# A change to a kernel

A Trainium2 kernel in raw Bass. Each change is traced through the code before it is run; then its result is given, and at the end why.

## The inputs

From the reference program:

~~~python
kernel_name = 'mk_flamingo_gated_d4_seqx_r8_b2e90d'
~~~

The reference program's inputs, by name, type and shape:

~~~text
x: float32 [8, 128, 128]
ctx_1024: float32 [8, 77, 128]
g_xattn: float32 [4]
g_ffn: float32 [4]
L0_xattn_W: float32 [128, 128]
L0_xattn_b: float32 [128]
L0_ffn_clip_x: float32 [1]
L0_ffn_clip_down: float32 [1]
L0_ffn_w_gate: float32 [352, 128]
L0_ffn_w_up: float32 [352, 128]
L0_ffn_w_down: float32 [128, 352]
L1_xattn_Wq: float32 [128, 128]
L1_xattn_bq: float32 [128]
L1_xattn_Wk: float32 [128, 128]
L1_xattn_bk: float32 [128]
L1_xattn_Wv: float32 [128, 128]
L1_xattn_bv: float32 [128]
L1_xattn_Wo: float32 [128, 128]
L1_xattn_bo: float32 [128]
L1_ffn_w_gate: float32 [512, 128]
L1_ffn_w_up: float32 [512, 128]
L1_ffn_w_down: float32 [128, 512]
L2_xattn_w_sim: float32 [384]
L2_xattn_b_sim: float32 [1]
L2_xattn_W_qv: float32 [512, 128]
L2_xattn_b_qv: float32 [128]
L2_ffn_w_gate: float32 [352, 128]
L2_ffn_w_up: float32 [352, 128]
L2_ffn_w_down: float32 [128, 352]
L3_xattn_w_q: float32 [128, 128]
L3_xattn_w_k: float32 [128, 128]
L3_xattn_w_v: float32 [128, 128]
L3_xattn_w_o: float32 [128, 128]
L3_ffn_W_in: float32 [128, 512]
L3_ffn_b_in: float32 [512]
L3_ffn_W_out: float32 [512, 128]
L3_ffn_b_out: float32 [128]
~~~

## The kernel

This version passes the check below. Parts that the changes do not touch are left out, as marked.

~~~python
from contextlib import ExitStack
import concourse.bass as bass
from concourse import mybir
F32 = mybir.dt.float32
BF16 = mybir.dt.bfloat16
ALU = mybir.AluOpType
ACT = mybir.ActivationFunctionType
AX = mybir.AxisListType
P = 128
B = 8
HB = B // 2
HT = HB * P
S = 77
# ... lines 14 to 16 left out
ROUND = 12582912.0
# ... lines 18 to 30 left out
        self.units = B // unit_batches
        self.cols = self.per_quad * S
# ... lines 33 to 44 left out
H1 = Heads(8, 2)
H3 = Heads(16, 1)
UPDATES = [2, 2, H1.units, B, 2, 2, H3.units, 3]
XR = [sum(UPDATES[:l]) for l in range(9)]
ZTN = {0: 0, 2: 2, 4: 4, 5: 6, 6: 8}
# ... lines 50 to 54 left out
def flamingo_stack(nc, x, ctx_in, g_xattn, g_ffn,
# ... lines 56 to 59 left out
    with ExitStack() as ctx:
        def sb(name, shape, dt=F32):
            return ctx.enter_context(nc.sbuf_tensor(name, shape, dt))
        def bank(name, shape=(P, 512), dt=F32):
            return ctx.enter_context(nc.psum_tensor(name, list(shape), dt))
        X = sb("X", [P, B, P])
        Z = sb("Z", [P, B, P])
        ZT = sb("ZT", [P, B, P])
        ZQ = sb("ZQ", [P, B, P])
        ZCT = sb("ZCT", [P, B, P], BF16)
        TMP = sb("TMP", [P, B, P])
# ... lines 71 to 79 left out
        identb = sb("identb", [P, P], BF16)
        ones = sb("ones", [P, P])
        gates = sb("gates", [P, 8])
        tg = sb("tg", [P, 8])
        zero = sb("zero", [P, 1])
        rnd = sb("rnd", [P, 1])
        minus_rh = sb("minus_rh", [P, 1])
# ... lines 87 to 91 left out
        H = sb("H", [P, 4096])
# ... lines 93 to 97 left out
        CT = sb("CT", [P, B, S])
# ... lines 99 to 147 left out
        hmask3 = sb("hmask3", [P, H3.per_quad])
        KT1 = A2[:, 0 * B * S:1 * B * S].rearrange("p (b s) -> p b s", b=B)
        KB1 = sb("KB1", [P, B, H1.per_quad, S])
        KT3 = A2[:, 1 * B * S:2 * B * S].rearrange("p (b s) -> p b s", b=B)
        KB3 = sb("KB3", [P, B, H3.per_quad, S])
# ... lines 153 to 156 left out
        QT = TMP
# ... lines 158 to 165 left out
        WF1c = sb("WF1c", [P, 12, P], BF16)
        WF1T = sb("WF1T", [P, 12, P], BF16)
        wsum = sb("wsum", [P, 3])
        wmean = sb("wmean", [P, 3])
# ... lines 170 to 173 left out
        wneg = sb("wneg", [P, 2])
        wcap = sb("wcap", [P, 1])
# ... lines 176 to 182 left out
        td1 = sb("td1", [P, 1])
        w3col = sb("w3col", [P, 3])
        bsim = sb("bsim", [1, 1])
        R2T = sb("R2T", [P, B, S])
# ... lines 187 to 207 left out
        w2a, w2s, w2i, w2m = (t[:, 0:NW2] for t in (f4a, f4s, f4i, f4m))
        W2N, W2U, W2A = (H[:, k * NW2 * 16:(k + 1) * NW2 * 16] for k in range(3))
# ... lines 210 to 218 left out
        WINT = sb("WINT", [P, 4, P])
        wina = sb("wina", [P, 4])
        wins = sb("wins", [P, 4])
        wini = sb("wini", [P, 4])
        bin3 = sb("bin3", [P, 4])
        WOUT = sb("WOUT", [P, 4, P])
        WOUTd = sb("WOUTd", [P, 4, P])
        wouta = sb("wouta", [P, 4])
        wouts = sb("wouts", [P, 4])
        wouti = sb("wouti", [P, 4])
        bout = sb("bout", [1, P])
        tbo = sb("tbo", [P, P])
        SB4 = bank("SB4", (P, 4, 512))
        SBK = [SB4[:, i, :] for i in range(4)]
        TB = [bank(f"TB{i}") for i in range(2)]
# ... lines 234 to 239 stand in the diff
        s_a0_relu = signal("a0_relu")
# ... lines 241 to 260 left out
        s_ct = signal("ct")
# ... lines 262 to 292 left out
        s_h2t = signal("h2t")
# ... lines 294 to 301 left out
        s_kb3 = signal("kb3")
# ... lines 303 to 307 left out
        s_ld_a2 = signal("ld_a2")
# ... lines 309 to 313 left out
        s_ld_f3 = signal("ld_f3")
# ... lines 315 to 324 left out
        s_qt = signal("qt")
        s_qt_psum = signal("qt_psum")
        s_r2t = signal("r2t")
# ... lines 328 to 333 left out
        s_tbo = signal("tbo")
        s_tbo_psum = signal("tbo_psum")
# ... lines 336 to 353 left out
        s_wf1_code = signal("wf1_code")
        s_wf1_mean = signal("wf1_mean")
        s_wf1_psum = signal("wf1_psum")
        s_wf1_sum = signal("wf1_sum")
        s_wf1t = signal("wf1t")
# ... lines 359 to 363 left out
        s_wf2_abs = signal("wf2_abs")
        s_wf2_n = signal("wf2_n")
        s_winr = signal("winr")
        s_winr_psum = signal("winr_psum")
        s_win_scale = signal("win_scale")
        s_wf2_q = signal("wf2_q")
        s_wf2_scale = signal("wf2_scale")
# ... lines 371 to 379 left out
        s_zct0 = signal("zct0")
        s_zct3 = signal("zct3")
        s_zht = signal("zht")
        s_zt = signal("zt")
        s_zt_psum = signal("zt_psum")
# ... lines 385 to 458 left out
        def _(eng):
            v = nc.gpsimd
            steps = [0]
            def step(ins):
                steps[0] += 1
                ins.then_inc(s_pool_step, 1)
            def settle():
                eng.wait_ge(s_pool_step, steps[0])
# ... lines 467 to 477 left out
            v.tensor_copy(identb[:, :], ident[:, :]).then_inc(s_consts, 1)
# ... lines 479 to 493 left out
            def block_keys(hd, kt, kb, mask, name, after, batches=range(B)):
                eng.wait_ge(s_kt, after)
                for b in batches:
                    v.tensor_tensor(
               kb[:, b, :, :], kt[:, b, :].unsqueeze(1).to_broadcast([P, hd.per_quad, S]),
               mask[:, :].unsqueeze(2).to_broadcast([P, hd.per_quad, S]), ALU.mult).then_inc(name, 1)
            v.memset(WD2T[:, 2, :], 0.0).then_inc(s_pads, 1)
            v.memset(SP[:, :, :].rearrange("p u (b k) -> p (u b) k", b=2)[:, :, H1.width:H1.pad], 0.0).then_inc(s_pads, 1)
            v.memset(V1[:, :, :, H1.e:H1.e + 1], 1.0).then_inc(s_v_ones, 1)
            v.memset(V3[:, :, :, H3.e:H3.e + 1], 1.0).then_inc(s_v_ones, 1)
# ... lines 504 to 508 left out
            eng.wait_ge(s_zct0, 2)
# ... lines 510 to 512 left out
            def add_bias(row, gate, normalised):
                step(v.tensor_tensor(row[:, :], row[:, :], tg[:, gate:gate + 1].to_broadcast([P, P]), ALU.mult))
                settle()
                eng.wait_ge(s_z_ready, normalised)
                v.tensor_tensor(X[:, :, :], X[:, :, :], row[:, :].unsqueeze(1).to_broadcast([P, B, P]),
                                ALU.add).then_inc(s_x_biased, 1)
            eng.wait_ge(s_ld_a1, 128)
            eng.wait_ge(s_gates_act, 1)
            add_bias(bo1, 1, 6 * HB)
            def blocks(t):
# ... lines 523 to 531 stand in the diff
            step(v.tensor_tensor(W2U, W2A, W2N, ALU.add))
            settle()
            step(v.tensor_tensor(W2N, W2A, W2U, ALU.subtract))
            settle()
            v.tensor_tensor(WF2[:, :, :], blocks(W2N), spread(w2m), ALU.mult).then_inc(s_wf2_q, 1)
            eng.wait_ge(s_win_scale, 2)
            win, wout = (t[:, :, :].rearrange("p c d -> p (c d)") for t in (WIN, WOUT))
            step(v.tensor_tensor(WIN[:, :, :], WINT[:, :, :], wini[:, :].unsqueeze(2).to_broadcast([P, 4, P]), ALU.mult))
            step(v.tensor_tensor(WOUT[:, :, :], WOUT[:, :, :], wouti[:, :].unsqueeze(2).to_broadcast([P, 4, P]),
                                 ALU.mult))
            settle()
            for op in (ALU.add, ALU.subtract):
                for t in (win, wout):
                    step(v.tensor_tensor(t, t, rnd[:, :].to_broadcast([P, 4 * P]), op))
# ... lines 546 to 552 stand in the diff
            v.memset(H2P[0][:, :, I0:384], 0.0).then_inc(s_pads, 1)
            rsqrt(4, 0)
# ... lines 555 to 582 left out
            eng.wait_ge(s_tbo, 1)
            v.tensor_tensor(XB[:, :, :], X[:, :, :],
                            tbo[:, :].unsqueeze(1).to_broadcast([P, B, P]), ALU.add).then_inc(s_xb, 1)
        @block.scalar
        def _(eng):
            act = nc.scalar.activation
            def evac(dst, src, name):
                act(dst, src, ACT.Copy).then_inc(name, 1)
# ... lines 591 to 599 left out
            eng.wait_ge(s_zt_psum, 1)
            evac(ZT[:, 0:HB, :], OB[0][:, :].rearrange("p (b d) -> p b d", d=P), s_zt)
            eng.wait_ge(s_ld_b0, 32)
            for g in range(2):
                eng.wait_ge(s_tq_psum, g + 1)
                act(TQT[:, g * HB:(g + 1) * HB, :],
                    SBK[1 + g][:, 0:HB * S].rearrange("p (b s) -> p b s", s=S),
                    ACT.Identity, bias=b0col[:, 0:1]).then_inc(s_tqt, 1)
            def half(t, g):
                return t[:, g * HB:(g + 1) * HB, :]
            def cols(bank_, n=P, count=HB):
                return bank_[:, 0:count * n].rearrange("p (b d) -> p b d", d=n)
            def z_transposed(l, g):
                eng.wait_ge(s_zt_psum, ZTN[l] + g + 1)
                evac(half(ZT, g), cols(TB[g]), s_zt)
            eng.wait_ge(s_zt_psum, 2)
            evac(half(ZT, 1), cols(OB[1]), s_zt)
            def exponentials(g):
                eng.wait_ge(s_s_sub, g + 1)
                act(half(PR, g), half(PR, g), ACT.Exp).then_inc(s_s_exp, 1)
# ... lines 620 to 631 left out
            act(tg[:, :], gates[:, :], ACT.Tanh).then_inc(s_gates_act, 1)
            act(clip_e[:, :], clips[:, :], ACT.Exp, scale=-1.0).then_inc(s_gates_act, 1)
# ... lines 634 to 641 left out
            for k in range(3):
                act(WF1r[:, 512 * k:512 * (k + 1)], WF1[:, 4 * k:4 * k + 4, :].rearrange("p c d -> p (c d)"),
                    ACT.Abs, accum_out=wsum[:, k:k + 1]).then_inc(s_wf1_sum, 1)
            eng.wait_ge(s_w3t_psum, 1)
            evac(W3T[:, :, :], cols(TB[0]), s_w3t)
            for g, src in enumerate((TB[1], SBK[3])):
                eng.wait_ge(s_ct2_psum, g + 1)
                act(CR[:, g * HB:(g + 1) * HB, :],
                    src[0:1, 0:HB * S].rearrange("p (b s) -> p b s", s=S),
                    ACT.Identity, bias=bsim[0:1, 0:1]).then_inc(s_cr, 1)
# ... lines 652 to 666 left out
            for g in range(2):
                eng.wait_ge(s_kt_psum, g + 1)
                act(half(KT1, g), SBK[g][:, 0:HB * S].rearrange("p (b s) -> p b s", s=S),
                    ACT.Identity, bias=bk1[:, 0:1]).then_inc(s_kt, 1)
            z_transposed_for_codes(0)
            eng.wait_ge(s_wf1_scale, 1)
            for k in range(3):
                act(WF1r[:, 512 * k:512 * (k + 1)], WF1[:, 4 * k:4 * k + 4, :].rearrange("p c d -> p (c d)"),
                    ACT.Copy, scale=wscale[:, k:k + 1], bias=ROUND).then_inc(s_wf1_sum, 1)
# ... lines 676 to 680 left out
            act(bq1s[:, :], bq1[:, :], ACT.Copy, scale=float(H1.e) ** -0.5).then_inc(s_act_step, 1)
            for n in range(6):
# ... lines 683 to 687 left out
                act(SG[0:r, n * HT:(n + 1) * HT], SBK[2 * (n % 2)][0:r, :],
                    ACT.Silu, scale=gs0[0:r, c:c + 1]).then_inc(s_silu, 1)
            eng.wait_ge(s_v_psum, 3)
            evac(V3[:, 0:HB, :, 0:H3.e].rearrange("p b h e -> p (b h) e"),
                 OB[1][0:S, :].rearrange("p (k e) -> p k e", e=H3.e), s_v)
            eng.wait_ge(s_wf1_round, 1)
            act(WF1c[:, :, :].rearrange("p c d -> p (c d)"), WF1r[:, 0:1536], ACT.Copy,
                bias=-ROUND).then_inc(s_wf1_code, 1)
            for n in range(6):
                r = I0C[n % 3]
                if n == 1:
                    eng.wait_ge(s_winr_psum, 1)
                    evac(WINT[:, :, :], cols(SBK[0]), s_winr)
# ... lines 701 to 706 stand in the diff
            eng.wait_ge(s_v_psum, 4)
            evac(V3[:, HB:B, :, 0:H3.e].rearrange("p b h e -> p (b h) e"),
                 SBK[3][0:S, :].rearrange("p (k e) -> p k e", e=H3.e), s_v)
# ... lines 710 to 735 stand in the diff
                        for i in range(2):
# ... lines 737 to 742 stand in the diff
                        eng.wait_ge(s_a_ot, n - 1)
                        src = (OB if k <= hd.units else TB)[1][:, 0:hd.ub * P].rearrange("p (b d) -> p b d", d=P)
                        if obias is not None:
                            act(OT[:, 0:hd.ub, :], src, ACT.Identity, bias=obias).then_inc(s_a_ote, 1)
                        else:
                            evac(OT[:, 0:hd.ub, :], src, s_a_ote)
                    if k == hd.units and between is not None:
# ... lines 750 to 758 stand in the diff
                eng.wait_ge(s_wf2_psum, 1)
                evac(WF2T[:, 0:4, :], cols(SBK[0]), s_wf2t)
                eng.wait_ge(s_wf2_psum, 2)
                evac(WF2T[:, 4:6, :], cols(SBK[1], count=2), s_wf2t)
                nc.scalar.preload_act_table(ACT.Silu)
            attention(2, H1, float(H1.e) ** -0.5, bq1s[:, 0:1], bv1[:, 0:1], 0, early_f1, weights_f2)
# ... lines 765 to 773 left out
            def silu1(b):
                eng.wait_ge(s_f1_gs, b // HB + 1)
                eng.wait_ge(s_gu, 6 + b + 1)
                act(SG[:, b * 512:(b + 1) * 512], SBK[2 * (b % 2)][:, :], ACT.Silu,
                    scale=gs1[:, b:b + 1]).then_inc(s_silu, 1)
            def scale1(n):
                eng.wait_ge(s_f1_cs, n + 1)
                for b in ((0, 1), (2, 3), (4, 5), (6,), (7,))[n]:
                    act(HQ[:, b * 512:(b + 1) * 512], H[:, b * 512:(b + 1) * 512], ACT.Copy,
                        scale=cs1[:, b:b + 1], bias=ROUND).then_inc(s_f1_q, 1)
            def codes1(b):
                eng.wait_ge(s_h1t_psum, b + 1)
                act(HC[:, b * 512:(b + 1) * 512], TB[b % 2][:, :], ACT.Copy,
                    bias=-ROUND).then_inc(s_h1_code_late, 1)
# ... lines 788 to 814 left out
            for g in range(2):
                eng.wait_ge(s_s_sub, 2 + g + 1)
                act(half(PR, g), half(PR, g), ACT.Exp).then_inc(s_s_exp, 1)
            eng.wait_ge(s_bt_sub, 1)
            act(be[:, 1, :], be[:, 0, :], ACT.Exp, accum_out=bm[:, 1:2]).then_inc(s_bt_exp, 1)
# ... lines 820 to 823 left out
            eng.wait_ge(s_kb3, B)
# ... lines 825 to 827 left out
            def f4_abs(n, nb):
                at = slice(n % 2 * W4, n % 2 * W4 + nb * 16)
                eng.wait_ge(s_f4_n, n + 1)
                act(F4A[:, at], F4N[:, at], ACT.Abs, scale=4194304.0).then_inc(s_f4_abs, 1)
# ... lines 832 to 845 left out
            z_transposed(5, 1)
# ... lines 847 to 850 left out
            silu2(range(6, 8))
# ... lines 852 to 859 stand in the diff
            eng.wait_ge(s_f3_gs, 1)
            for n in range(8):
                g, c = divmod(n, 4)
                eng.wait_ge(s_gu, 22 + n + 1)
                act(H[:, n * HT:(n + 1) * HT], SBK[n % 4][:, :], ACT.Gelu,
                    scale=gs3[:, c:c + 1], bias=bin3[:, c:c + 1]).then_inc(s_gelu, 1)
            eng.wait_ge(s_f3_qi, 1)
            for n in range(4, 8):
                act(SG[:, n * HT:(n + 1) * HT], H[:, n * HT:(n + 1) * HT],
                    ACT.Copy, scale=qi[:, 3:4], bias=ROUND).then_inc(s_f3_q, 1)
        @block.vector
        def _(eng):
# ... lines 872 to 874 left out
            def step(ins):
                steps[0] += 1
                ins.then_inc(s_dve_step, 1)
                return steps[0]
            def settle():
                eng.wait_ge(s_dve_step, steps[0])
            def half(t, g):
                return t[:, g * HB:(g + 1) * HB, :]
            def hb(g):
                return slice(g * HB, (g + 1) * HB)
            def cols(bank_, n=P, count=HB):
                return bank_[:, 0:count * n].rearrange("p (b d) -> p b d", d=n)
            def absmax(dst, src, axis=AX.X):
                return v.tensor_reduce(dst, src, axis, ALU.max, apply_absolute_value=True)
# ... lines 889 to 900 left out
            def normalise(l, g):
                eng.wait_ge(s_rstd, 2 * l + g + 1)
                for b in range(g * HB, (g + 1) * HB):
                    ts(Z[:, b, :], X[:, b, :], meanvar[:, b, 0:1], rstd[:, b:b + 1],
                       ALU.subtract, ALU.mult).then_inc(s_z_ready, 1)
# ... lines 906 to 911 left out
            def global_max(k, src, axis):
                absmax(pm[:, 0:1], src, axis).then_inc(s_g_pm, 1)
# ... lines 914 to 926 left out
           mask[:, :], ident[:, :].rearrange("p (q h e) -> p h q e", q=4, e=hd.e), AX.XY, ALU.add).then_inc(s_hmasks, 1)
# ... lines 928 to 992 left out
            v.reciprocal(wscale[:, :], wmean[:, :]).then_inc(s_wf1_scale, 1)
# ... lines 994 to 998 left out
            for g in range(2):
# ... lines 1000 to 1004 left out
                ts(half(ZCT, g), half(ZQ, g), ROUND, None, ALU.subtract).then_inc(s_zct0, 1)
# ... lines 1006 to 1018 left out
            absmax(pm[:, 0:1], hm[:, 0:6], AX.X).then_inc(s_g_pm, 1)
# ... lines 1020 to 1031 left out
            def rounded(n, scaled_done):
                r = I0C[n % 3]
                eng.wait_ge(s_dve_step, scaled_done)
                ts(HQ[0:r, n * HT:(n + 1) * HT], SG[0:r, n * HT:(n + 1) * HT], -128.0, ROUND,
                   ALU.max, ALU.add).then_inc(s_f0_q, 1)
            done = scaled(0)
            for n in range(6):
                after = scaled(n + 1) if n < 5 else None
                if n == 0:
                    eng.wait_ge(s_wf1_code, 1)
# ... lines 1042 to 1044 left out
            for g in range(2):
                eng.wait_ge(s_f0_o, g + 1)
                step(stt(half(TMP, g), cols(OB[g]), hscale[:, 0:1],
# ... lines 1048 to 1055 stand in the diff
                    if l == 2 and u == 0:
                        eng.wait_ge(s_x_biased, 1)
                    eng.wait_ge(s_a_y, n + 1)
                    b = slice(u * hd.ub, (u + 1) * hd.ub)
                    stt(X[:, b, :], OB[1][:, 256:256 + hd.ub * P].rearrange("p (b d) -> p b d", d=P),
                        tg[:, gate:gate + 1], X[:, b, :], ALU.mult, ALU.add).then_inc(s_x_ready, 1)
                def divide(u):
                    n = units_before + u
                    eng.wait_ge(s_a_o, n + 1)
                    o = OB[0][:, 0:hd.ub * hd.out].rearrange("p (k e) -> p k e", e=hd.e + 1)
                    k = hd.ub * hd.n
                    step(v.reciprocal(rcu[:, 0:k], o[:, :, hd.e]))
                    settle()
                    if n > 0:
                        eng.wait_ge(s_a_ot, n)
                    tt(ON[:, 0:hd.ub, :].rearrange("p b (h e) -> p (b h) e", e=hd.e), o[:, :, 0:hd.e],
                       rcu[:, 0:k].unsqueeze(2).to_broadcast([P, k, hd.e]), ALU.mult).then_inc(s_a_on, 1)
# ... lines 1073 to 1093 left out
                def stats_of_unit(u):
                    eng.wait_ge(s_x_ready, XR[l] + u + 1)
# ... lines 1096 to 1106 stand in the diff
                        stats_of_unit(k - 2)
                        if (k - 1) * hd.ub == HB:
                            mean_and_variance(0)
# ... lines 1110 to 1143 stand in the diff
            def z_scale(g, done):
                eng.wait_ge(s_f1_tiny, g + 1)
                eng.wait_ge(s_dve_step, done)
                return step(stt(qd1[:, hb(g)], am1[:, hb(g)], 1.0 / 127.0, dtiny[:, hb(g)], ALU.mult, ALU.max))
            def z_inverse(g, done):
                eng.wait_ge(s_dve_step, done)
                return step(v.reciprocal(qi1[:, hb(g)], qd1[:, hb(g)]))
# ... lines 1151 to 1153 left out
            def z_codes(g, done):
                eng.wait_ge(s_dve_step, done)
                ts(half(ZC, g), half(ZQ, g), ROUND, ROUND, ALU.add, ALU.subtract).then_inc(s_z_q, 1)
            def gate_factor1(g):
                eng.wait_ge(s_rstd, 6 + g + 1)
                b = hb(g)
                stt(gs1[:, b], qd1[:, b], wneg[:, 0:1], rstd[:, b], ALU.mult, ALU.mult).then_inc(s_f1_gs, 1)
            def limits1(g):
                eng.wait_ge(s_rstd, 6 + g + 1)
                b = hb(g)
                cap = step(stt(li1[:, b], qd1[:, b], wcap[:, 0:1], rstd[:, b], ALU.mult, ALU.mult))
                step(stt(ut1[:, b], qd1[:, b], td1[:, 0:1], rstd[:, b], ALU.mult, ALU.mult))
                eng.wait_ge(s_dve_step, cap)
                return step(v.reciprocal(lim1[:, b], li1[:, b]))
            inverse_of_half = [0, 0]
            def first_half_f1():
                inverse_of_half[0] = z_inverse(0, z_scale(0, largest_z(0)))
# ... lines 1171 to 1177 stand in the diff
                tt(H[:, b * 512:(b + 1) * 512], SBK[2 * (b % 2) + 1][:, :],
                   SG[:, b * 512:(b + 1) * 512], ALU.mult).then_inc(s_h_ready, 1)
            def top1(b):
                eng.wait_ge(s_h_ready, 6 + b + 1)
                return step(absmax(hm1[:, b:b + 1], H[:, b * 512:(b + 1) * 512]))
# ... lines 1183 to 1188 left out
            def code_scale1(n, done):
                eng.wait_ge(s_dve_step, done)
                v.reciprocal(cs1[:, pieces(n)], hr1[:, pieces(n)]).then_inc(s_f1_cs, 1)
            def codes1(b):
                eng.wait_ge(s_h1t_psum, b + 1)
                ts(HC[:, b * 512:(b + 1) * 512], TB[b % 2][:, :], ROUND, None, ALU.subtract).then_inc(s_h1_code, 1)
# ... lines 1195 to 1197 left out
            def update1(b):
                at = b % HB if b < HB + 2 else b - (HB + 2)
                bank_ = OB[1] if HB <= b < HB + 2 else OB[0]
                stt(X[:, b, :], bank_[:, at * P:(at + 1) * P], co1[:, b:b + 1], X[:, b, :],
                    ALU.mult, ALU.add).then_inc(s_x_ready, 1)
# ... lines 1203 to 1294 left out
            def fp4_top(n):
                at, src = fp4_blocks(n)
# ... lines 1297 to 1322 left out
            def fp4_numbers(n, done):
                at, src = fp4_blocks(n)
# ... lines 1325 to 1338 left out
            def added4(g):
                eng.wait_ge(s_a2_y, g + 1)
                stt(half(X, g), cols(SBK[g]), tg[:, 2:3], half(X, g), ALU.mult, ALU.add).then_inc(s_x_ready, 1)
            def token_stats(l, b):
                return step(v.bn_stats(stats[:, b, :], X[:, b, :]))
            def added5(g):
                eng.wait_ge(s_f2_o, g + 1)
                stt(half(X, g), cols(OB[g]), tg[:, 6:7], half(X, g), ALU.mult, ALU.add).then_inc(s_x_ready, 1)
# ... lines 1347 to 1376 left out
            scale = fp4_scale(2, top)
# ... lines 1378 to 1381 left out
            for q in range(1, 4):
                top = fp4_top(2 + q)
                scale = fp4_scale(2 + q, top)
# ... lines 1385 to 1393 left out
            for i in range(2):
                at = W4 + i * I0
                tt(H2P[1][:, 2 + i, 0:I0].rearrange("p (k s) -> p k s", s=16),
                   F4N[:, at:at + I0].rearrange("p (k s) -> p k s", s=16),
                   f4s[:, at // 16:at // 16 + I0 // 16].unsqueeze(2).to_broadcast([P, I0 // 16, 16]),
# ... lines 1399 to 1410 stand in the diff
            settle()
# ... lines 1412 to 1415 left out
            step(v.reciprocal(qi[:, 2:3], qs[:, 2:3]))
# ... lines 1417 to 1421 left out
            for g in range(2):
                ts(half(ZT, g), half(ZQ, g), ROUND, None, ALU.subtract).then_inc(s_zct3, 1)
            ts(gs3[:, :], wins[:, :], qs[:, 2:3], None, ALU.mult).then_inc(s_f3_gs, 1)
# ... lines 1425 to 1431 left out
            v.reciprocal(qi[:, 3:4], qs[:, 3:4]).then_inc(s_f3_qi, 1)
# ... lines 1433 to 1451 left out
            for n, (b0, b1) in enumerate(LAST):
                eng.wait_ge(s_f3_o, n + 1)
                stt(TMP[:, b0:b1, :], cols((OB[0], OB[1], TB[0])[n], count=b1 - b0), hscale[:, 1:2], XB[:, b0:b1, :], ALU.mult, ALU.add).then_inc(s_x_ready, 1)
        @block.tensor
        def _(eng):
            mm = nc.tensor.matmul
            tr = nc.tensor.transpose
            def half(t, g):
                return t[:, g * HB:(g + 1) * HB, :]
            def halves(g):
                return [(i, g * HB + i) for i in range(HB)]
            def keep_busy(n, bank_):
                for _ in range(n):
                    mm(bank_[:, :], identb[:, :], identb[:, :].unsqueeze(1).to_broadcast([P, 4, P]),
                       start=True, stop=True)
# ... lines 1467 to 1474 left out
            tr(SBK[0][:, 0:P], W0[:, :], ident[:, :]).then_inc(s_w0t_psum, 1)
            def transpose_z(l, g, n, src=None, name=s_z_ready, sig=s_zt_psum, banks=TB):
                eng.wait_ge(name, n)
                for i, b in halves(g):
                    last = tr(banks[g][:, i * P:(i + 1) * P], (src or Z)[:, b, :], ident[:, :])
                last.then_inc(sig, 1)
# ... lines 1481 to 1527 left out
            eng.wait_ge(s_ld_a2, 64)
# ... lines 1529 to 1533 left out
            mm(SBK[2][:, 0:3], ones[:, :], wsum[:, :], start=True, stop=True).then_inc(s_wf1_mean, 1)
# ... lines 1535 to 1547 left out
            mm(SBK[3][:, 0:P], ones[:, :], diag[:, :], start=True, stop=True).then_inc(s_wf0_psum, 1)
# ... lines 1549 to 1575 left out
            for n in range(6):
# ... lines 1577 to 1580 left out
                if c == 0:
                    eng.wait_ge(s_zct0, g + 1)
# ... lines 1583 to 1587 left out
                mm(SBK[2 * (n % 2)][0:r, :], WF0T[:, c, 0:r], rhs, start=True, stop=True)
                mm(SBK[2 * (n % 2) + 1][0:r, :], WF0T[:, 3 + c, 0:r], rhs, start=True, stop=True).then_inc(s_gu, 1)
            eng.wait_ge(s_v, 2)
            values_of(W3T[:, 2, :], OB[1], 0)
            global_max(1)
            eng.wait_ge(s_ld_f3, 112)
# ... lines 1594 to 1604 stand in the diff
                        last = mm(OB[g][:, i * P:(i + 1) * P], HC[0:r, at:at + P], WD0T[0:r, c, :],
                                  start=(c == 0 and i == 0), stop=(c == 2), skip_group_check=True)
                last.then_inc(s_f0_o, 1)
            eng.wait_ge(s_h_ready, 6)
# ... lines 1609 to 1638 stand in the diff
                    if u > 0:
                        eng.wait_ge(s_a_sub, 2 * n)
                    for i in range(hd.ub):
                        b = u * hd.ub + i
                        for j in range(4):
                            q = slice(QUAD * j, QUAD * (j + 1))
                            last = mm(SBK[j][:, i * hd.cols:(i + 1) * hd.cols], QT[q, b, :],
                                      kb[q, b, :, :].rearrange("p h s -> p (h s)"), start=True, stop=True)
                    last.then_inc(s_a_s, 1)
                def transpose_probabilities(u):
# ... lines 1649 to 1656 stand in the diff
                            last = tr(TB[(3 * n + t) % 2][:, (k - k0) * P:(k - k0 + 1) * P],
                                      SP[:, u % 2, k * P:(k + 1) * P], ident[:, :])
                        last.then_inc(s_a_t, 1)
                def apply_values(u):
                    n = units_before + u
                    if u == 0:
                        eng.wait_ge(vname, vcount)
                        eng.wait_ge(s_tbo, 1)
                    else:
                        eng.wait_ge(s_a_on, n)
                    eng.wait_ge(s_a_te, 3 * (n + 1))
                    for i in range(hd.ub):
                        for c in range(hd.ch):
                            h0 = first_head(hd, c)
                            k = min(3, hd.n - h0) * (hd.e + 1)
                            at = i * hd.out + h0 * (hd.e + 1)
                            last = mm(OB[0][:, at:at + k], PTT[:, u % 2, i * hd.ch + c, :],
                                      vc[:, u * hd.ub + i, c, 0:k], start=(c == 0), stop=(c == hd.ch - 1),
                                      skip_group_check=True)
# ... lines 1676 to 1681 stand in the diff
                        last = tr((OB if u < hd.units - 1 else TB)[1][:, i * P:(i + 1) * P], ON[:, i, :], ident[:, :])
                    last.then_inc(s_a_ot, 1)
                def output(u):
                    eng.wait_ge(s_a_ote, units_before + u + 1)
                    if u == hd.units - 1:
                        eng.wait_ge(s_x_ready, x_before + u)
                    for i in range(hd.ub):
                        o = OB[1][:, 256 + i * P:256 + (i + 1) * P]
# ... lines 1690 to 1701 stand in the diff
                        elif k == hd.units:
                            transpose_weights_f2()
                    if k >= 2:
# ... lines 1705 to 1711 stand in the diff
                    if l == 2 and k > hd.units:
# ... lines 1713 to 1719 stand in the diff
                eng.wait_ge(s_wf2_q, 1)
                for c in range(6):
                    last = tr(SBK[c // 4][:, (c % 4) * P:(c % 4 + 1) * P], WF2Q[:, c * P:(c + 1) * P], ident[:, :])
# ... lines 1723 to 1733 left out
            def transpose_z_codes(g):
                eng.wait_ge(s_z_q, g + 1)
                eng.wait_ge(s_a_te, 3 * H1.units)
# ... lines 1737 to 1741 left out
            eng.wait_ge(s_wf1t, 3)
# ... lines 1743 to 1773 left out
            def down1(b):
                if b == 0:
                    eng.wait_ge(s_a_on, H1.units)
# ... lines 1777 to 1840 left out
            tr(TB[1][:, 0:B], bt[:, :], ident[0:B, 0:B]).then_inc(s_bt_col, 1)
# ... lines 1842 to 1869 left out
            for b in range(B):
                if b == 2:
                    transpose_z(5, 1, 2, ZQ, s_f4_done)
                if b % HB == 0:
                    eng.wait_ge(s_zt, ZTN[5] + b // HB + 1)
# ... lines 1875 to 1883 left out
                mm(SBK[2 * (b % 2) + 1][:, 2 * P:I0], ZT[:, b, :], WF2T[:, 5, 0:96], start=True, stop=True).then_inc(s_gu, 1)
            def down2(b):
                eng.wait_ge(s_h2t, b + 1)
# ... lines 1887 to 1891 left out
            for b in range(B):
# ... lines 1893 to 1902 left out
                if b >= 2:
                    eng.wait_ge(s_h2t, b - 1)
                else:
                    eng.wait_ge(s_zt, ZTN[5] + 2)
                for c in range(3):
                    last = tr(TB[b % 2][:, c * P:(c + 1) * P], H2P[b // HB][:, b % HB, c * P:(c + 1) * P], ident[:, :])
# ... lines 1909 to 1914 stand in the diff
            eng.wait_ge(s_a_sub, 2 * (H1.units + H3.units))
            eng.wait_ge(s_a_on, H1.units + H3.units)
            eng.wait_ge(s_a_te, 3 * (H1.units + H3.units))
            transpose_z(7, 0, 14 * HB + HB, sig=s_zc_psum)
            keep_busy(16, SBK[0])
            transpose_z(7, 1, 14 * HB + 2 * HB, sig=s_zc_psum)
            keep_busy(2, SBK[0])
# ... lines 1922 to 1972 left out
~~~

## The check

Each version is built for the chip and then run in the instruction-level simulator with its race detector on. The run must end, and the outputs must be finite and agree with the reference within bounds. A version can fail by a data race, a semaphore race, a deadlock, NaN or inf, wrong values, a read of memory that it has not written, or a refusal by the build. The simulator fills memory that was never written with NaN and refuses most reads of bytes that still belong to an earlier tile.

## Change 1, to the kernel above

~~~diff
--- before.py
+++ after.py
@@ -234,6 +234,7 @@
         OB = [bank(f"OB{i}") for i in range(2)]
         TBb = [t[:, :].bitcast(BF16) for t in TB]
         OB1b = OB[1][:, :].bitcast(BF16)
+        SBK2b = SBK[2].bitcast(BF16)
         def signal(name):
             return ctx.enter_context(nc.semaphore(name))
         s_a0_o = signal("a0_o")
@@ -523,9 +524,11 @@
                 return t.rearrange("p (k s) -> p k s", s=16)
             def spread(t):
                 return t.unsqueeze(2).to_broadcast([P, NW2, 16])
+            block_keys(H3, KT3, KB3, hmask3, s_kb3, 4, range(0, HB))
             eng.wait_ge(s_wf2_scale, 2)
             eng.wait_ge(s_x_ready, XR[2])
             v.tensor_tensor(blocks(W2N), WF2[:, :, :], spread(w2i), ALU.mult).then_inc(s_wf2_n, 1)
+            block_keys(H3, KT3, KB3, hmask3, s_kb3, 4, range(HB, B))
             eng.wait_ge(s_wf2_abs, 2)
             step(v.tensor_tensor(W2A, W2A, minus_rh[:, :].to_broadcast([P, NW2 * 16]), ALU.subtract))
             settle()
@@ -546,7 +549,6 @@
                 settle()
             v.tensor_tensor(WOUTd[:, :, :], WOUT[:, :, :],
                             wouts[:, :].unsqueeze(2).to_broadcast([P, 4, P]), ALU.mult).then_inc(s_win_code, 1)
-            block_keys(H3, KT3, KB3, hmask3, s_kb3, 4)
             rsqrt_and_guard(3, 0, 1e-5 / 127.0, s_f1_tiny)
             rsqrt_and_guard(3, 1, 1e-5 / 127.0, s_f1_tiny)
             eng.wait_ge(s_wf1_code, 1)
@@ -701,6 +703,7 @@
                 eng.wait_ge(s_f0_q, n + 1)
                 act(HC[0:r, n * HT:(n + 1) * HT], HQ[0:r, n * HT:(n + 1) * HT],
                     ACT.Copy, bias=-ROUND).then_inc(s_h_code, 1)
+            nc.scalar.preload_act_table(ACT.Exp)
             for g in range(2):
                 eng.wait_ge(s_kt_psum, g + 3)
                 evac(half(KT3, g), SBK[g][:, 0:HB * S].rearrange("p (b s) -> p b s", s=S), s_kt)
@@ -710,26 +713,29 @@
             for k in range(3):
                 eng.wait_ge(s_wf1_psum, k + 1)
                 evac(WF1T[:, 4 * k:4 * k + 4, :],
-                     TBb[k % 2][:, 0:HT].rearrange("p (b d) -> p b d", d=P), s_wf1t)
+                     (TBb[0], TBb[1], SBK2b)[k][:, 0:HT].rearrange("p (b d) -> p b d", d=P), s_wf1t)
             def less_mean(l, g, batches=None):
                 for b in batches or range(g * HB, (g + 1) * HB):
                     eng.wait_ge(s_ln_aggr, 2 * HB * l + b + 1)
                     act(Z[:, b, :], X[:, b, :], ACT.Identity, scale=-1.0,
                         bias=meanvar[:, b, 0:1]).then_inc(s_z_ready, 1)
             def attention(l, hd, qscale, qbias, obias, units_before, early=None, between=None):
-                for g in range(2):
-                    z_transposed(l, g)
+                def inputs(g):
+                    eng.wait_ge(s_zt_psum, ZTN[l] + g + 1)
+                    evac(half(ZT, g), cols((TB[0], OB[1])[g]), s_zt)
+                def queries(g):
                     eng.wait_ge(s_qt_psum, 2 * (l // 4) + g + 1)
+                    src = cols((TB[0], OB[1])[g])
                     if qbias is not None:
                         eng.wait_ge(s_act_step, 1)
-                        act(half(QT, g), cols(TB[g]), ACT.Identity, bias=qbias, scale=qscale).then_inc(s_qt, 1)
+                        act(half(QT, g), src, ACT.Identity, bias=qbias, scale=qscale).then_inc(s_qt, 1)
                     else:
-                        act(half(QT, g), cols(TB[g]), ACT.Copy, scale=qscale).then_inc(s_qt, 1)
+                        act(half(QT, g), src, ACT.Copy, scale=qscale).then_inc(s_qt, 1)
+                inputs(0)
+                queries(0)
                 if l == 2:
-                    eng.wait_ge(s_wf2_n, 1)
-                    act(W2A, W2N, ACT.Abs, scale=4194304.0).then_inc(s_wf2_abs, 1)
-                    eng.wait_ge(s_wf2_abs, 1)
-                    act(W2A, W2A, ACT.Relu, bias=minus_rh[:, 0:1]).then_inc(s_wf2_abs, 1)
+                    inputs(1)
+                    queries(1)
                 for k in range(hd.units + 2):
                     n = units_before + k
                     if k < hd.units:
@@ -737,6 +743,8 @@
                             eng.wait_ge(s_a_sub, 2 * n + i + 1)
                             part = SP[:, k % 2, hd.piece_at(i):hd.piece_at(i) + PIECE]
                             act(part, part, ACT.Exp).then_inc(s_a_exp, 1)
+                    if k == 0 and l == 6:
+                        inputs(1)
                     if k == hd.units and early is not None:
                         early()
                     if k >= 2:
@@ -750,9 +758,16 @@
                         between()
                     if k < hd.units:
                         for i, (k0, k1) in enumerate(GROUPS):
+                            if k == 0 and l == 6 and i == 2:
+                                queries(1)
                             eng.wait_ge(s_a_t, 3 * n + i + 1)
                             evac(PTT[:, k % 2, k0:k1, :], cols(TB[(3 * n + i) % 2], count=k1 - k0), s_a_te)
-            nc.scalar.preload_act_table(ACT.Exp)
+                    if l == 2 and k == 0:
+                        eng.wait_ge(s_wf2_n, 1)
+                        act(W2A, W2N, ACT.Abs, scale=4194304.0).then_inc(s_wf2_abs, 1)
+                    if l == 2 and k == 1:
+                        eng.wait_ge(s_wf2_abs, 1)
+                        act(W2A, W2A, ACT.Relu, bias=minus_rh[:, 0:1]).then_inc(s_wf2_abs, 1)
             def early_f1():
                 less_mean(3, 0)
             def weights_f2():
@@ -852,8 +867,8 @@
             f4_abs(4, NB4)
             h2_transposed(range(0, 4))
             f4_abs(5, NB4)
+            nc.scalar.preload_act_table(ACT.Exp)
             h2_transposed(range(4, 8))
-            nc.scalar.preload_act_table(ACT.Exp)
             attention(6, H3, float(H3.e) ** -0.5, None, None, H1.units)
             nc.scalar.preload_act_table(ACT.Gelu)
             z_transposed_for_codes(4)
@@ -1048,8 +1063,10 @@
                          wd0row[:, :].unsqueeze(1).to_broadcast([P, HB, P]), ALU.mult, ALU.mult))
                 settle()
                 tt(half(X, g), half(TMP, g), half(X, g), ALU.add).then_inc(s_x_ready, 1)
+                if g == 1:
+                    normalise(2, 0)
                 stats_of(2, g, XR[1] + g + 1)
-            def attention(l, hd, units_before, first_half, behind):
+            def attention(l, hd, units_before, first_half, behind, between):
                 gate = l // 2
                 def update(u):
                     n = units_before + u
@@ -1096,11 +1113,14 @@
                     for b in range(u * hd.ub, (u + 1) * hd.ub):
                         step(v.bn_stats(stats[:, b, :], X[:, b, :]))
                 for k in range(-1, hd.units + 2):
+                    if k == 1:
+                        divide(0)
                     if k + 1 < hd.units:
                         maxima_and_differences(k + 1)
+                        between(k + 1)
                     if k == hd.units:
                         first_half()
-                    if 1 <= k <= hd.units:
+                    if 2 <= k <= hd.units:
                         divide(k - 1)
                     if k >= 2:
                         update(k - 2)
@@ -1110,34 +1130,37 @@
                     if k == hd.units:
                         behind()
                 mean_and_variance(1)
-            normalise(2, 0)
-            normalise(2, 1)
             eng.wait_ge(s_ld_f2, 80)
             step(absmax(w2a, WF2[:, :, :]))
-            settle()
-            step(ts(w2s, w2a, 1.0 / 6.0, 1e-12, ALU.mult, ALU.max))
-            settle()
-            v.reciprocal(w2i, w2s).then_inc(s_wf2_scale, 1)
-            ts(w2m, w2s, -1.0, None, ALU.mult).then_inc(s_wf2_scale, 1)
-            eng.wait_ge(s_winr, 1)
-            step(absmax(wina[:, :], WINT[:, :, :]))
-            eng.wait_ge(s_ld_f3, 112)
-            step(absmax(wouta[:, :], WOUT[:, :, :]))
-            settle()
-            step(ts(wins[:, :], wina[:, :], 1e-8, 1.0 / 127.0, ALU.max, ALU.mult))
-            step(ts(wouts[:, :], wouta[:, :], 1e-8, 1.0 / 127.0, ALU.max, ALU.mult))
-            settle()
-            v.reciprocal(wini[:, :], wins[:, :]).then_inc(s_win_scale, 1)
-            v.reciprocal(wouti[:, :], wouts[:, :]).then_inc(s_win_scale, 1)
-            eng.wait_ge(s_ld_a2, 64)
-            eng.wait_ge(s_ct, 2)
-            ts(R2T[:, :, :], CT[:, :, :], w3col[:, 2:3], w3col[:, 0:1], ALU.mult, ALU.add).then_inc(s_r2t, 1)
-            step(ts(wneg[:, :], wmean[:, 0:2], -1.0, None, ALU.mult))
-            step(ts(wcap[:, :], wmean[:, 1:2], 127.0e5, None, ALU.mult))
-            settle()
-            step(ts(td1[:, :], wneg[:, 1:2], wmean[:, 2:3], tg[:, 5:6], ALU.mult, ALU.mult))
-            eng.wait_ge(s_tbo_psum, 1)
-            ts(tbo[:, :], OB[0][:, 0:P], tg[:, 7:8], None, ALU.mult).then_inc(s_tbo, 1)
+            normalise(2, 1)
+            def weights_between(u):
+                if u == 0:
+                    settle()
+                    step(ts(w2s, w2a, 1.0 / 6.0, 1e-12, ALU.mult, ALU.max))
+                    settle()
+                    v.reciprocal(w2i, w2s).then_inc(s_wf2_scale, 1)
+                    ts(w2m, w2s, -1.0, None, ALU.mult).then_inc(s_wf2_scale, 1)
+                    eng.wait_ge(s_tbo_psum, 1)
+                    ts(tbo[:, :], OB[0][:, 0:P], tg[:, 7:8], None, ALU.mult).then_inc(s_tbo, 1)
+                if u == 2:
+                    eng.wait_ge(s_winr, 1)
+                    step(absmax(wina[:, :], WINT[:, :, :]))
+                    eng.wait_ge(s_ld_f3, 112)
+                    step(absmax(wouta[:, :], WOUT[:, :, :]))
+                    settle()
+                    step(ts(wins[:, :], wina[:, :], 1e-8, 1.0 / 127.0, ALU.max, ALU.mult))
+                    step(ts(wouts[:, :], wouta[:, :], 1e-8, 1.0 / 127.0, ALU.max, ALU.mult))
+                    settle()
+                    v.reciprocal(wini[:, :], wins[:, :]).then_inc(s_win_scale, 1)
+                    v.reciprocal(wouti[:, :], wouts[:, :]).then_inc(s_win_scale, 1)
+                if u == 3:
+                    eng.wait_ge(s_ld_a2, 64)
+                    eng.wait_ge(s_ct, 2)
+                    ts(R2T[:, :, :], CT[:, :, :], w3col[:, 2:3], w3col[:, 0:1], ALU.mult, ALU.add).then_inc(s_r2t, 1)
+                    step(ts(wneg[:, :], wmean[:, 0:2], -1.0, None, ALU.mult))
+                    step(ts(wcap[:, :], wmean[:, 1:2], 127.0e5, None, ALU.mult))
+                    settle()
+                    step(ts(td1[:, :], wneg[:, 1:2], wmean[:, 2:3], tg[:, 5:6], ALU.mult, ALU.mult))
             def largest_z(g):
                 eng.wait_ge(s_z_ready, 6 * HB + HB * (g + 1))
                 return step(absmax(am1[:, hb(g)], half(Z, g)))
@@ -1171,7 +1194,7 @@
             def codes_f1():
                 z_codes(0, z_times(0, inverse_of_half[0]))
                 gate_factor1(0)
-            attention(2, H1, 0, first_half_f1, codes_f1)
+            attention(2, H1, 0, first_half_f1, codes_f1, weights_between)
             limits1(0)
             def inner1(b):
                 eng.wait_ge(s_silu, 6 + b + 1)
@@ -1399,12 +1422,14 @@
                    ALU.mult).then_inc(s_f4_last, 1)
             normalise(6, 0)
             added5(1)
-            normalise(6, 1)
+            def second_inputs(u):
+                if u == 0:
+                    normalise(6, 1)
             def first_half_f3():
                 normalise(7, 0)
                 eng.wait_ge(s_z_ready, 15 * HB)
                 step(absmax(pm[:, 1:2], half(Z, 0), AX.XY))
-            attention(6, H3, H1.units, first_half_f3, lambda: None)
+            attention(6, H3, H1.units, first_half_f3, lambda: None, second_inputs)
             normalise(7, 1)
             eng.wait_ge(s_z_ready, 16 * HB)
             step(absmax(gm2[:, 0:1], half(Z, 1), AX.XY))
@@ -1594,11 +1619,19 @@
             for c in range(4):
                 last = tr(SBK[0][:, c * P:(c + 1) * P], WIN[:, c, :], ident[:, :])
             last.then_inc(s_winr_psum, 1)
-            keep_busy(6, SBK[2])
+            keep_busy(3, SBK[2])
+            eng.wait_ge(s_wf1_code, 1)
+            eng.wait_ge(s_zct0, 2)
+            for k in range(3):
+                for c in range(4):
+                    last = tr((TBb[0], TBb[1], SBK2b)[k][:, c * P:(c + 1) * P], WF1c[:, 4 * k + c, :], identb[:, :])
+                last.then_inc(s_wf1_psum, 1)
             eng.wait_ge(s_v, 3)
             for g in range(2):
                 for c in range(3):
                     r = I0C[c]
+                    if g + c > 0:
+                        keep_busy(2, SBK[3])
                     eng.wait_ge(s_h_code, 3 * g + c + 1)
                     for i in range(HB):
                         at = (3 * g + c) * HT + i * P
@@ -1609,30 +1642,24 @@
             eng.wait_ge(s_winr, 1)
             keys(W3T[:, 1, :])
             values_of(W3T[:, 2, :], SBK[3], 1)
-            eng.wait_ge(s_wf1_code, 1)
-            eng.wait_ge(s_zct0, 2)
-            for k in range(3):
-                if k == 2:
-                    eng.wait_ge(s_wf1t, 1)
-                for c in range(4):
-                    last = tr(TBb[k % 2][:, c * P:(c + 1) * P], WF1c[:, 4 * k + c, :], identb[:, :])
-                last.then_inc(s_wf1_psum, 1)
             def attention(l, hd, wq, wo, kb, kname, vc, vname, vcount, units_before, x_before):
+                qn = 2 * (l // 4)
+                def inputs(g):
+                    transpose_z(l, g, HB * (2 * l + g + 1), banks=(TB[0], OB[1]))
+                def queries(g):
+                    eng.wait_ge(s_zt, ZTN[l] + g + 1)
+                    mm((TB[0], OB[1])[g][:, :], wq, half(ZT, g).rearrange("p b t -> p (b t)"),
+                       start=True, stop=True).then_inc(s_qt_psum, 1)
                 eng.wait_ge(s_kt, 4)
-                if l == 6:
-                    keep_busy(8, SBK[1])
                 if l == 2:
                     eng.wait_ge(s_v, 4)
                     eng.wait_ge(s_wf1t, 3)
-                for g in range(2):
-                    transpose_z(l, g, HB * (2 * l + g + 1))
-                    eng.wait_ge(s_zt, ZTN[l] + g + 1)
-                    mm(TB[g][:, :], wq, half(ZT, g).rearrange("p b t -> p (b t)"), start=True, stop=True).then_inc(s_qt_psum, 1)
+                    inputs(0)
+                queries(0)
                 eng.wait_ge(kname, B)
                 if l == 2:
                     eng.wait_ge(s_x_ready, XR[2])
                     mm(OB[0][:, 0:P], ones[0:1, :], bout[:, :], start=True, stop=True).then_inc(s_tbo_psum, 1)
-                qn = 2 * (l // 4)
                 def scores(u):
                     n = units_before + u
                     eng.wait_ge(s_qt, qn + (u * hd.ub) // HB + 1)
@@ -1649,8 +1676,8 @@
                     n = units_before + u
                     for t, (k0, k1) in enumerate(GROUPS):
                         eng.wait_ge(s_a_exp, 2 * n + min(t, 1) + 1)
-                        if u == 0:
-                            eng.wait_ge(s_qt, qn + 2)
+                        if l == 6 and u == 0 and t == 2:
+                            queries(1)
                         if 3 * n + t >= 2:
                             eng.wait_ge(s_a_te, 3 * n + t - 1)
                         for k in range(k0, k1):
@@ -1676,6 +1703,7 @@
                     last.then_inc(s_a_o, 1)
                 def transpose_heads(u):
                     eng.wait_ge(s_a_on, units_before + u + 1)
+                    eng.wait_ge(s_qt, qn + 2)
                     if 0 < u < hd.units - 1:
                         eng.wait_ge(s_x_ready, x_before + u)
                     for i in range(hd.ub):
@@ -1690,12 +1718,20 @@
                         last = mm(o, OT[:, i, :], wo, start=True, stop=True)
                     last.then_inc(s_a_y, 1)
                 scores(0)
-                keep_busy(10, OB[1])
+                if l == 2:
+                    inputs(1)
+                    keep_busy(5, TB[1])
+                    queries(1)
+                    keep_busy(6, TB[1])
+                else:
+                    keep_busy(15, TB[1])
                 for k in range(hd.units + 2):
+                    if k == 1:
+                        apply_values(0)
                     if k + 1 < hd.units:
                         scores(k + 1)
-                    if k == 0:
-                        keep_busy(5, OB[1])
+                    if l == 6 and k == 0:
+                        inputs(1)
                     if k >= hd.units:
                         if l == 6:
                             keep_busy(3 if k == hd.units else 2, SBK[0])
@@ -1705,7 +1741,7 @@
                         transpose_heads(k - 2)
                     if l == 2 and k > hd.units:
                         transpose_weights_later()
-                    if 1 <= k <= hd.units:
+                    if 2 <= k <= hd.units:
                         apply_values(k - 1)
                     if k >= 2:
                         output(k - 2)
@@ -1713,7 +1749,8 @@
                         transpose_z_codes(0)
                     if k < hd.units:
                         transpose_probabilities(k)
-                    if k < 2:
+                    if k == 1:
+                        eng.wait_ge(s_qt, qn + 2)
                         keep_busy(4, OB[1])
             def transpose_weights_f2():
                 eng.wait_ge(s_a_sub, 2 * H1.units)
@@ -1909,6 +1946,8 @@
                 last.then_inc(s_h2t_psum, 1)
                 if b >= 1:
                     down2(b - 1)
+            eng.wait_ge(s_h2t, B - 1)
+            transpose_z(6, 0, HB * 13, banks=(TB[0], OB[1]))
             down2(B - 1)
             attention(6, H3, W3T[:, 0, :], W3T[:, 3, :], KB3, s_kb3, VC3, s_vc3_placed, 16 * N_PLACE3,
                       H1.units, XR[6])
~~~

### Trace

1. The hunks, in order:
- `SBK2b`, a bf16 view of `SBK[2]`.
- Pool: the `block_keys(H3, ...)` work moves ahead, split `range(0, HB)` / `range(HB, B)` around the `W2N` multiply; semaphores `s_kt`, `s_kb3`.
- Scalar: the Exp table preloads move; the third `WF1T` group is read from `SBK2b`.
- Scalar attention: `inputs`/`queries` read `TB[0]` and `OB[1]`. For l=6 the second half runs inside k=0. The `W2A` Abs and Relu move to the ends of k=0 and k=1.
- Vector: `normalise(2, 0)` moves into the g=1 trip; `divide(0)` precedes `maxima_and_differences(2)`; `between(u)` carries the weight work, and `normalise(6, 1)` for l=6.
- Tensor: the WF1 transposes precede the down projection; `keep_busy` changes bank; the z transposes and queries use `TB[0]`/`OB[1]`; `apply_values(0)` precedes `scores(2)`; `transpose_z(6, 0, ...)` precedes `down2(7)`.

2. `SBK2b`: `SBK[2]` is `SB4[:, 2, :]`, 512 fp32 in one 2 KiB bank, hence 1024 bf16. Four 128-column transposes fill 0..511 with aligned pairs. The Trainium skill's PSUM page says 2-byte transposes land correctly at unit step with even, aligned runs, which holds here. Source, identity and output are all bf16.

3. Early WF1 transposes: can `SBK[2]` still be being read? Its last reader is the Silu of n=5. Tensor has passed `global_max(1)`, whose input is `hm[:, 0:6]`, and the old code already wrote `SBK[2]` with `keep_busy` here. The data chain Silu, product, maximum, `s_g_pm` orders it. For TB, `s_zct0 >= 2` is retained. The bank `global_max` uses is in left-out lines, so a clash on TB through it cannot be excluded from print.

4. Does waiting for `s_wf1_code` there close a cycle? Scalar issues WF1c before its first `s_h_code`, and the old next wait was `s_h_code >= 1`. WF1c therefore already had to finish without the down projection. Its V3 evacuation needs `s_v_psum` 3, issued by `values_of` above. No cycle.

5. Between those transposes and the `WF1T` evacuation, Tensor writes OB (down), `SBK[3]` (`keep_busy`, values) and `SBK[0]`/`[1]` (keys). `TB[0]` is next written by `inputs(0)`, after `s_wf1t >= 3`; scores write `SBK[2]` later still. The new `keep_busy(2, SBK[3])` comes before `s_h_ready >= 6`. Could Vector still be reading `SBK[3]`? It runs only after `s_h_code >= 1`, which follows `s_f0_q` 1, which follows the global maximum over all six products. Closed.

6. Vector `normalise(2, 0)` at g=1 waits `s_rstd >= 5`. `stats_of(2, 0, XR[1] + 1)` ran in the g=0 trip. Pool's corresponding `rsqrt` is left out, but nothing printed makes it need the second half. The `s_z_ready` order remains 17..20, then 21..24. QT is TMP: Scalar writes QT half 0 only after `s_z_ready` 20, which follows statistics that waited for the addition reading TMP half 0. Half 1 follows 24 in the same way.

7. l=2, Tensor: `inputs(0)` writes `TB[0]`; `queries(0)` waits `s_zt >= 3` and overwrites it; `s_x_ready >= 4` then protects OB[0] for tbo and also OB[1], both read by the gated update. `scores(0)` waits `s_qt >= 1`, releasing `TB[0]`. `inputs(1)` waits `s_z_ready >= 24` and writes OB[1]; `queries(1)` waits `s_zt >= 4`. `normalise(2, 1)` is issued before Vector's attention, and Scalar does both halves before its loop, so all progress.

8. The removed `s_qt >= qn + 2` in `transpose_probabilities` guarded `TB[1]`, which no longer holds a query. OB[1] gains that wait in `transpose_heads` and before the k=1 `keep_busy(4, OB[1])`. The n=0 groups use TB[0], TB[1], TB[0]; the third waits `s_a_te >= 1`.

9. Weight chain: H1 has 4 units. Vector k=-1 runs maxima(0), then `between(0)`, giving `s_wf2_scale` 2; its `s_tbo_psum` wait is met because tbo was issued before `scores(0)`. Pool makes its first four KB3 blocks from finished KT3, then `s_wf2_n`. Scalar's Abs at k=0 follows the `s_a_te` 3 evacuation, and Relu at k=1 gives `s_wf2_abs` 2. Pool then emits `s_wf2_q`. `between(2)` runs at k=1 and gives `s_win_scale` 2; `between(3)` runs at k=2. The consumers of `s_wf2_q` visible in attention come at k=4 or later.

10. Does Pool's early KB3 wait deadlock? `s_kt >= 4` needs Scalar's KT3 evacuations, which need `keys(W3T[:, 1, :])` from Tensor. These precede attention and use none of the Pool results now behind the wait. KB3 gets eight increments in total, so `eng.wait_ge(kname, B)` is reachable.

11. l=2 k=1: Tensor `apply_values(0)` needs `s_a_te >= 3`, `s_tbo` and values, then issues `scores(2)`. Vector calls `divide(0)` (`s_a_o >= 1`) before maxima(2) (scores(2)). `scores(2)` needs `s_a_sub >= 4`, already given by maxima(1) at k=0. The two orders agree. At k=2 `transpose_heads(0)` precedes `apply_values(1)`, which waits `s_a_on >= 1`; `divide(1)` waits `s_a_ot >= 1`. With `2 <= k <= units`, units 1..3 are each handled once and unit 0 at k=1.

12. Moved reads: `wneg` and `wcap` settle inside `between(3)` before `td1`; later `divide` settles cover `td1` before `limits1`. `gate_factor1(0)` runs at k=4. `s_r2t` now comes at k=2; its waiter is in left-out lines.

13. Before l=6: `s_h2t >= 7` releases `TB[0]` from b=6, then `transpose_z(6, 0, 52)` writes it. Does 52 depend on `down2(7)`? `normalise(6, 0)` stands before `added5(1)` in Vector, so it needs only the first-half update from `down2(3)`. `down2(7)` then waits `s_h2t >= 8`, releasing `TB[1]` for `keep_busy(15, TB[1])`. Scalar's h2 evacuations precede its `inputs(0)`. No cycle is visible.

14. l=6, n=4: `scores(0)` waits `s_qt >= 3`. Vector maxima(0) raises `s_a_sub` to 10, then `normalise(6, 1)` brings `s_z_ready` to 56. Tensor `scores(1)` needs 10, then `inputs(1)` writes OB[1], whose previous reader `added5(1)` precedes the second-half statistics. Scalar, after two Exps, evacuates it (`s_zt` 10).

15. Tensor t=0,1 fill TB[0], TB[1]; at t=2 `queries(1)` waits `s_zt >= 10`, already issued by Scalar before PTT evacuation. Scalar at i=2 waits `s_qt_psum >= 4`, issued by Tensor before the t=2 `s_a_te` wait of 13. Both sides meet at the same place. `scores(4)`, the first half-1 unit, waits `s_qt >= 4`. `apply_values(0)` needs `s_a_te >= 15`, reached after that.

16. The Exp preloads: between the first preload and attention only Copy follows; the second precedes only h2 evacuations. Values do not change.

17. Forecast: every printed bank reuse has a wait that follows its last reader, and the handshakes count out. The riskiest new access is `queries(1)`/`inputs(1)` in OB[1], closed by `eng.wait_ge(s_qt, qn + 2)` in `transpose_heads` and at k=1. What remains open is the unprinted TB use around `global_max` and the unprinted Pool order; a race would be the likeliest failure. A pass is expected.

Verdict before the run: it passes the check (chance of passing: 77 in 100).

### Result

The version passed the check.

## Why change 1 passed

A near version failed with a data race:

~~~text
PsumBankConflict: PSUM bank conflict (core 0): Activation READ(SB4) and the earlier PE WRITE(SB4) both use PSUM bank 0, partitions 0-31, and nothing orders them: the earlier instruction is PE instruction #201 and engine Activation is only synchronized with PE instructions through #192.
Prior Instruction I-1983 :  PE Matmult out=[dt.float32@SB4_set:[[2048, 128], [1, 512]]] in=[dt.bfloat16@identb_set:[[128, 128], [0, 4], [1, 128]], dt.bfloat16@identb_set:[[128, 128], [1, 128]]] start_tensor_calc=True stop_tensor_calc=True tile_size=(128, 128) tile_position=(0, 0) 
[cut]
~~~

From that version to this one:

~~~diff
--- before.py
+++ after.py
@@ -1643,5 +1643,4 @@
             keys(W3T[:, 1, :])
             values_of(W3T[:, 2, :], SBK[3], 1)
-            keep_busy(4, SBK[0])
             def attention(l, hd, wq, wo, kb, kname, vc, vname, vcount, units_before, x_before):
                 qn = 2 * (l // 4)
~~~

After `keys(W3T[:, 1, :])`, Scalar still has to read the key results: it waits `eng.wait_ge(s_kt_psum, g + 3)`, then copies `SBK[g]` into `KT3`. That wait covers only Tensor work up to the key matmul's signal.

In this version the next printed Tensor write to `SBK[0]` is `scores(0)` inside attention, behind `eng.wait_ge(s_kt, 4)`. That count arrives only when both halves have been copied out, so reader and writer are ordered.

The near version put `keep_busy(4, SBK[0])` directly after `values_of(W3T[:, 2, :], SBK[3], 1)`, before that wait. The message's write into SB4 bank 0 takes both inputs from `identb`, as `keep_busy` does, and the deleted line is the only difference. The Activation read is likely the half-0 `KT3` copy; the message does not name it. Activation was synchronized through PE #192, while the write was #201.

The deciding rule comes from the message and the code: a bank read needs an order against every PE write to it, later fillers included. The Trainium skill's PSUM page says two engines on one bank and quadrant at once collide without arbitration. A filler that ran before the copy would also replace the keys.

On a chip. No chip run of this version is shown, and a pass in the simulator leaves that open.

The trace in hindsight. The forecast was right. One detail of step 4 is false: in the old code the next wait after the filler was `eng.wait_ge(s_v, 3)`, and only then `s_h_code >= 1`. Its conclusion stands, because neither the first V3 evacuation nor WF1c needs the down projection. Steps 7, 8, 11, 14 and 15 carried it: their counts recompute, such as `s_zt` 3 and 10, `s_qt_psum` 4, `s_a_te` 13 and 15, `s_a_sub` 4 and 10.

The trace never closed the place where the near version broke. Step 5 listed `SBK[0]`/`[1]` (keys) as written, but did not ask when Scalar's `KT3` copies finish, and step 10 used `s_kt >= 4` only for Pool. The Tensor wait `eng.wait_ge(s_kt, 4)` went unnamed.

Step 3 rested on the unprinted bank of `global_max`, step 6 on unprinted Pool `rsqrt` lines, and step 12 on an unprinted `s_r2t` waiter. In the simulator, the pass settles these.

To carry over. When filler matmuls are moved or added next to matmuls whose results another engine copies out of PSUM, check that the filler's bank is free: if the filler follows those matmuls and writes a bank that is being copied out, the wait for the copy-out must come before the filler, not only before the next real write.
